# A change to a kernel

A Trainium2 kernel in Tile for eight cores. Each change is traced through the code before it is run; then its result is given, and at the end why.

## The inputs

From the reference program:

~~~python
kernel_name = 'mk_adaln_d2_jaxref_r4_b434e5'
~~~

The reference program's inputs, by name, type and shape, before any split over the cores:

~~~text
L0_attn_hidden_states: bfloat16 [4, 1024, 256]
L0_attn_Wq: bfloat16 [256, 256]
L0_attn_Wk_down: bfloat16 [64, 256]
L0_attn_Wv_down: bfloat16 [64, 256]
L0_attn_q_to_latent: bfloat16 [16, 16, 64]
L0_attn_v_up: bfloat16 [16, 64, 16]
L0_attn_Wout: bfloat16 [256, 256]
L0_ffn_Wr: bfloat16 [256, 16]
L0_ffn_br: bfloat16 [16]
L0_ffn_W1: bfloat16 [16, 256, 256]
L0_ffn_b1: bfloat16 [16, 256]
L0_ffn_g1: bfloat16 [16, 256]
L0_ffn_be1: bfloat16 [16, 256]
L0_ffn_W2: bfloat16 [16, 256, 256]
L0_ffn_b2: bfloat16 [16, 256]
L0_c: bfloat16 [4, 256]
L0_wmod: bfloat16 [256, 1536]
L1_attn_w_qkv: bfloat16 [768, 256]
L1_attn_w_proj: bfloat16 [256, 256]
L1_attn_b_proj: bfloat16 [256]
L1_attn_w_dwc: bfloat16 [256, 3]
L1_attn_b_dwc: bfloat16 [256]
L1_ffn_router_w: bfloat16 [256, 8]
L1_ffn_router_b: bfloat16 [8]
L1_ffn_expert_w: bfloat16 [8, 256, 256]
L1_ffn_expert_b: bfloat16 [8, 256]
L1_c: bfloat16 [4, 256]
L1_wmod: bfloat16 [256, 1536]
~~~

## The kernel

This version passes the check below. Parts that the changes do not touch are left out, as marked.

~~~python
import contextlib
import numpy as np
import ml_dtypes
import concourse.bass as bass
from concourse import mybir
from concourse.kernels.custom_comms.mesh import tile_mesh_allgather_device
BF = mybir.dt.bfloat16
F32 = mybir.dt.float32
I32 = mybir.dt.int32
ACTF = mybir.ActivationFunctionType
ALU = mybir.AluOpType
AX = mybir.AxisListType
GROUPS = [list(range(8))]
def input_shard_spec():
    pair = ("core_a", "core_b")
    return {
        "L0_attn_hidden_states": (pair, None, None),
        "L0_c": (pair, None),
        "L1_c": (pair, None),
    }
AFTER = (
    "t3 b0 t3 b0 t3 b0 t3 b0 b0 b0 b0 t3 b0 t3 b0 a1 a1 b0 b0 b0 b0 a1 b0 b0 a1 c1 b0 a1 flag a1 c1 b0 a1 c1 if b0 a1 "
    "b1 k0 b1 b1 b1 b1 b1 k0 b1 b1 b1 b1 k0 b1 b1 k0 b1 b1 k0 b1 k0 b1 b1").split()
def _const_tables():
    p = np.arange(128)
    i = np.arange(64)
    tab = np.zeros((2, 64, 192), np.float32)
    for c in range(2):
        tab[c, p[1:64], p[1:64]] = 1.0
        tab[c, 0, 64:128] = 1.0 - c
        tab[c, :, 128:192] = -1e30 * (i[None, :] < i[:, None])
        tab[c, 0, 128:192] = -1e30
    tab = np.concatenate([tab, tab], axis=1)
    com = np.zeros((128, 456), np.float32)
    com[:, 0:128] = np.eye(128)
    com[:, 128:256] = p[:, None] < p[None, :]
    com[:, 256:264] = p[:, None] // 16 == np.arange(8)[None, :]
    com[:, 264:328] = np.arange(1, 65)[None, :]
    com[:, 328:456] = 1.0
    den = np.zeros((128, 4, 128), np.float32)
    bcs = np.zeros((128, 4, 128), np.float32)
    for q in range(4):
        for hq in range(4):
            den[32 * hq + 16, q, 32 * hq + 8 * q:32 * hq + 8 * q + 8] = 1.0
            bcs[32 * hq + 8 * q, q, 32 * hq:32 * hq + 32] = 1.0
    com = np.concatenate([com, den.reshape(128, -1), bcs.reshape(128, -1)], axis=1)
    return tab.astype(ml_dtypes.bfloat16), com.astype(ml_dtypes.bfloat16)
def kernel(tc, ins, outs):
    nc = tc.nc
    out = outs[0]
    V, A, G, PE, SY = nc.vector, nc.scalar, nc.gpsimd, nc.tensor, nc.sync
    tab_np, com_np = _const_tables()
    tab_d = nc.inline_tensor(tab_np, name="parity_table")
    com_d = nc.inline_tensor(com_np, name="common_table")
    def after(inst, *firsts):
        for f in firsts:
            tc.add_manual_dep(inst.ins, f.ins.name, mybir.DependencyInfo(mybir.DependencyClass.NoSync, mybir.DependencyReason.DATA),
                              reason="keep the activation tables apart")
    with contextlib.ExitStack() as es:
        W = es.enter_context(tc.tile_pool(name="w", bufs=1))
        S = es.enter_context(tc.tile_pool(name="s", bufs=3))
        PS = es.enter_context(tc.tile_pool(name="ps", bufs=2, space=bass.MemoryType.PSUM))
        def pbig():
            return PS.tile([128, 2, 512], F32, name="pbig", tag="big", bufs=2)
        def pmid(name="pmid"):
            return PS.tile([128, 512], F32, name=name, tag="mid", bufs=2)
        def pacc(name="pacc"):
            return PS.tile([128, 512], F32, name=name, tag="acc", bufs=2)
        def bfv(ps):
            return ps.bitcast(BF)
        cT = W.tile([128, 2, 2], BF, name="cT")
        wmod = W.tile([128, 2, 2, 1536], BF, name="wmod")
        def load_c(eng, ly):
            eng.dma_start(out=cT[:, ly, :], in_=ins["L%d_c" % ly][0, :].rearrange("(c p) -> p c", p=128))
        def load_wmod(eng, ly, lo, hi):
            eng.dma_start(out=wmod[:, ly, :, lo:hi], in_=ins["L%d_wmod" % ly][:, lo:hi].rearrange("(c p) m -> p c m", p=128))
        pid = SY.partition_id()
        par = SY.snap(pid % 2)
        load_c(A, 0)
        com = W.tile([128, 1480], BF, name="com")
        A.dma_start(out=com[:, 0:456], in_=com_d[:, 0:456])
        load_wmod(A, 0, 0, 512)
        ident = com[:, 0:128]
        upper = com[:, 128:256]
        hmask = com[:, 256:264]
        iota1 = com[:, 264:328]
        ones = com[:, 328:456]
        densel = com[:, 456:968].rearrange("p (q x) -> p q x", q=4)
        bcsel = com[:, 968:1480].rearrange("p (q x) -> p q x", q=4)
        hid = ins["L0_attn_hidden_states"][0].rearrange("(j t c p) e -> c t p j e", t=2, c=2, p=64)
        xo = W.tile([128, 4, 256], BF, name="xo")
        xt = W.tile([128, 4, 256], BF, name="xt")
        for dst, pr in ((xo, par), (xt, 1 - par)):
            for t in range(2):
                SY.dma_start(out=dst[64 * t:64 * t + 64], in_=hid[bass.ds(pr, 1)][0, t])
        mask = W.tile([128, 192], BF, name="mask")
        SY.dma_start(out=mask[:], in_=tab_d[bass.ds(par, 1)][0])
        wk_nat = W.tile([128, 256], BF, name="wk_nat")
        A.dma_start(out=wk_nat[0:64, :], in_=ins["L0_attn_Wk_down"][:, :])
        A.dma_start(out=wk_nat[64:128, :], in_=ins["L0_attn_Wk_down"][:, :])
        wq_nat = W.tile([128, 2, 256], BF, name="wq_nat")
        A.dma_start(out=wq_nat[:], in_=ins["L0_attn_Wq"][:, :].rearrange("(c p) e -> p c e", p=128))
        q2l = W.tile([128, 2, 64], BF, name="q2l")
        A.dma_start(out=q2l[:], in_=ins["L0_attn_q_to_latent"][:, :, :].rearrange("(c h) d l -> (h d) c l", c=2))
        wv_nat = W.tile([64, 256], BF, name="wv_nat")
        SY.dma_start(out=wv_nat[:], in_=ins["L0_attn_Wv_down"][:, :])
        vup = W.tile([64, 16, 16], BF, name="vup")
        SY.dma_start(out=vup[:], in_=ins["L0_attn_v_up"][:, :, :].rearrange("h l d -> l h d"))
        SY.dma_start(out=com[:, 456:1480], in_=com_d[:, 456:1480])
        load_wmod(SY, 0, 512, 1536)
        wout_nat = W.tile([128, 2, 256], BF, name="wout_nat")
        SY.dma_start(out=wout_nat[:], in_=ins["L0_attn_Wout"][:, :].rearrange("(c p) e -> p c e", p=128))
        wr = W.tile([128, 2, 16], BF, name="wr")
        SY.dma_start(out=wr[:], in_=ins["L0_ffn_Wr"][:, :].rearrange("(c p) e -> p c e", p=128))
        brow = W.tile([128, 16], BF, name="brow")
        G.memset(brow[:], 0.0)
        SY.dma_start(out=brow[0:1, :], in_=ins["L0_ffn_br"][:].unsqueeze(0))
        b12 = W.tile([128, 3, 256], BF, name="b12")
        G.memset(b12[:], 0.0)
        SY.dma_start(out=b12[0:16, 0, :], in_=ins["L0_ffn_b1"][:, :])
        SY.dma_start(out=b12[0:16, 1, :], in_=ins["L0_ffn_b2"][:, :])
        SY.dma_start(out=b12[0:16, 2, :], in_=ins["L0_ffn_be1"][:, :])
        w1 = W.tile([128, 2, 16, 256], BF, name="w1")
        w2 = W.tile([128, 2, 16, 256], BF, name="w2")
        for wt, nm in ((w1, "L0_ffn_W1"), (w2, "L0_ffn_W2")):
            for e4 in range(4):
                es_ = slice(4 * e4, 4 * e4 + 4)
                for c in range(2):
                    SY.dma_start(out=wt[:, c, es_], in_=ins[nm][es_, 128 * c:128 * c + 128, :].rearrange("e p h -> p e h"))
        G1 = W.tile([128, 8, 256], BF, name="G1")
        for ei in range(2):
            SY.dma_start(out=G1[64 * ei:64 * ei + 64], in_=ins["L0_ffn_g1"][ei:16:2, :].unsqueeze(0).to_broadcast([64, 8, 256]))
        load_c(SY, 1)
        load_wmod(SY, 1, 0, 1536)
        wqkv_nat = W.tile([128, 6, 256], BF, name="wqkv_nat")
        SY.dma_start(out=wqkv_nat[:], in_=ins["L1_attn_w_qkv"][:, :].rearrange("(c p) e -> p c e", p=128))
        wp_nat = W.tile([128, 2, 256], BF, name="wp_nat")
        SY.dma_start(out=wp_nat[:], in_=ins["L1_attn_w_proj"][:, :].rearrange("(c p) e -> p c e", p=128))
        bprow = W.tile([1, 256], BF, name="bprow")
        SY.dma_start(out=bprow[:], in_=ins["L1_attn_b_proj"][:].unsqueeze(0))
        wdw = W.tile([128, 2, 3], BF, name="wdw")
        SY.dma_start(out=wdw[:], in_=ins["L1_attn_w_dwc"][:, :].rearrange("(c p) k -> p c k", p=128))
        bdw = W.tile([128, 2], BF, name="bdw")
        SY.dma_start(out=bdw[:], in_=ins["L1_attn_b_dwc"][:].rearrange("(c p) -> p c", p=128))
        rw = W.tile([128, 2, 8], BF, name="rw")
        SY.dma_start(out=rw[:], in_=ins["L1_ffn_router_w"][:, :].rearrange("(c p) e -> p c e", p=128))
        rbrow = W.tile([1, 8], BF, name="rbrow")
        SY.dma_start(out=rbrow[:], in_=ins["L1_ffn_router_b"][:].unsqueeze(0))
        we = W.tile([128, 2, 8, 256], BF, name="we")
        for c in range(2):
            SY.dma_start(out=we[:, c], in_=ins["L1_ffn_expert_w"][:, 128 * c:128 * c + 128, :].rearrange("e p h -> p e h"))
        eb = W.tile([8, 256], BF, name="eb")
        SY.dma_start(out=eb[:], in_=ins["L1_ffn_expert_b"][:, :])
        vid = V.partition_id()
        vpar = V.snap(vid % 2)
        vpeer = V.snap((vid // 2) * 2 + (1 - vpar))
        mhalf = W.tile([128, 16], F32, name="mhalf")
        G.memset(mhalf[:], -0.5)
        sel16 = W.tile([128, 16, 64], BF, name="sel16")
        iotaE = W.tile([128, 64, 16], BF, name="iotaE")
        last_pow = [None]
        def layernorm(xs, n, tag):
            st = S.tile([128, n, 6], F32, name="st" + tag, tag="st%d" % n)
            mv = S.tile([128, n, 2], F32, name="mv" + tag, tag="mv%d" % n)
            rs = S.tile([128, n], F32, name="rs" + tag, tag="rs%d" % n)
            for i, x in enumerate(xs):
                V.bn_stats(out=st[:, i, :], in_=x)
                V.bn_aggr(out=mv[:, i, :], in_=st[:, i, :])
            V.tensor_scalar(out=rs[:], in0=mv[:, :, 1], scalar1=1e-5, scalar2=None, op0=ALU.add)
            last_pow[0] = G.tensor_tensor(out=rs[:], in0=rs[:], in1=mhalf[:, 0:n], op=ALU.pow)
            return mv, rs
        def norm_apply(dst, x, mv, rs, i):
            V.tensor_scalar(out=dst, in0=x, scalar1=mv[:, i, 0:1], scalar2=rs[:, i:i + 1], op0=ALU.subtract, op1=ALU.mult)
        mods = W.tile([128, 2, 6, 2], F32, name="mods")
        sc = W.tile([128, 2, 2], BF, name="sc")
        gmod = W.tile([128, 2, 2, 2], F32, name="gmod")
        gbc = W.tile([128, 2, 256], F32, name="gbc")
        def silu_c(ly):
            th = S.tile([128, 2], F32, name="th")
            A.activation(out=th[:], in_=cT[:, ly, :], func=ACTF.Tanh, scale=0.5)
            V.tensor_scalar(out=th[:], in0=th[:], scalar1=1.0, scalar2=0.5, op0=ALU.add, op1=ALU.mult)
            V.tensor_tensor(out=sc[:, ly, :], in0=th[:], in1=cT[:, ly, :], op=ALU.mult)
        def mod_cols(ly, ks):
            pm = pmid("modp")
            for k in ks:
                for cc in range(2):
                    col = 2 * k + cc
                    for kc in range(2):
                        PE.matmul(pm[:, col:col + 1], lhsT=wmod[:, ly, kc, col * 128:(col + 1) * 128],
                                  rhs=sc[:, ly, kc:kc + 1], start=(kc == 0), stop=(kc == 1))
            k0 = ks[0]
            V.tensor_copy(out=mods[:, ly, k0:k0 + len(ks), :].rearrange("p a b -> p (a b)"), in_=pm[:, 2 * k0:2 * (k0 + len(ks))])
            for k in ks:
                if k in (1, 4):
                    V.tensor_scalar(out=mods[:, ly, k, :], in0=mods[:, ly, k, :], scalar1=1.0, scalar2=None, op0=ALU.add)
        def gate_vec(ly):
            src = mods[:, ly, 2:6:3, :]
            sg = S.tile([128, 2, 2], F32, name="sg")
            ab = S.tile([128, 2, 2], F32, name="ab")
            V.tensor_scalar(out=sg[:], in0=src, scalar1=0.0, scalar2=2.0, op0=ALU.is_ge, op1=ALU.mult)
            V.scalar_tensor_tensor(out=ab[:], in0=sg[:], scalar=-1.0, in1=src, op0=ALU.add, op1=ALU.mult)
            V.tensor_scalar(out=ab[:], in0=ab[:], scalar1=0.25, scalar2=None, op0=ALU.max)
            V.scalar_tensor_tensor(out=gmod[:, ly], in0=sg[:], scalar=-1.0, in1=ab[:], op0=ALU.add, op1=ALU.mult)
        def gate_rows(ly):
            hi = S.tile([128, 2], BF, name="ghi")
            lo = S.tile([128, 2], F32, name="glo")
            V.tensor_copy(out=hi[:], in_=gmod[:, ly, 1, :])
            V.tensor_tensor(out=lo[:], in0=gmod[:, ly, 1, :], in1=hi[:], op=ALU.subtract)
            dg = S.tile([128, 2, 2, 128], BF, name="dg", bufs=1)
# ... lines 210 to 221 left out
        AT_cm = tc.tile_pool(name="at", bufs=1)
        AT = AT_cm.__enter__()
        hT = AT.tile([128, 2, 8, 2, 64], BF, name="hT")
        def ln0(j):
# ... lines 226 to 228 left out
            for o, src in enumerate((xo, xt)):
                xn = S.tile([128, 256], BF, name="xn0", bufs=4)
# ... lines 231 to 238 left out
        bd = AT.tile([128, 2, 8, 64], BF, name="bd", tag="bdwos")
# ... lines 240 to 242 left out
        wkT = AT.tile([128, 2, 128], BF, name="wkT")
# ... lines 244 to 246 left out
        V.tensor_scalar(out=wkT[:], in0=bfv(pk)[:, 0:256].rearrange("p (a b) -> p a b", a=2), scalar1=0.125,
                        scalar2=None, op0=ALU.mult)
        wql = AT.tile([128, 2, 1024], BF, name="wql", tag="wqlpw")
# ... lines 250 to 258 left out
        wv = AT.tile([128, 2, 256], BF, name="wv")
# ... lines 260 to 266 left out
        kT = AT.tile([128, 8, 128], BF, name="kT")
        qT = AT.tile([128, 8, 512], BF, name="qT")
        vv = AT.tile([128, 8, 16, 32], BF, name="vv")
        G.memset(vv[:, :, :, 16:32], 0.0)
        G.memset(vv[:, :, :, 16:17], 1.0)
        def make_k(half):
            pk2 = pmid("pk2")
            for cc in range(2):
                PE.matmul(pk2[:], lhsT=wkT[:, cc, :], rhs=hT[:, cc, 4 * half:4 * half + 4].rearrange("p a b c -> p (a b c)"),
                          start=(cc == 0), stop=(cc == 1))
            V.tensor_copy(out=kT[:, 4 * half:4 * half + 4, :].rearrange("p a b -> p (a b)"), in_=pk2[:])
        def make_q(hp, eng):
            pq = pmid("pq")
            for cc in range(2):
                PE.matmul(pq[:].rearrange("p (a b) -> p a b", a=8), lhsT=wql[:, cc, hp * 128:(hp + 1) * 128],
                          rhs=hT[:, cc, :, 0, :], start=(cc == 0), stop=(cc == 1))
            if eng is A:
                A.copy(out=qT[:, hp, :], in_=pq[:])
            else:
                V.tensor_copy(out=qT[:, hp, :], in_=pq[:])
        def make_v(k, eng):
            pvv = pmid("pvv")
            for kk in range(2):
                for cc in range(2):
                    PE.matmul(pvv[:, kk * 256:(kk + 1) * 256], lhsT=hT[:, cc, k + kk].rearrange("p a b -> p (a b)"),
                              rhs=wv[:, cc, :], start=(cc == 0), stop=(cc == 1))
            o_ = vv[:, k:k + 2, :, 0:16]
            i_ = pvv[:].rearrange("p (k a b) -> p k a b", k=2, a=16)
            if eng is A:
                A.copy(out=o_, in_=i_)
            else:
                V.tensor_copy(out=o_, in_=i_)
        woT = AT.tile([128, 4, 256], BF, name="woT")
        wrs = W.tile([128, 2, 16], BF, name="wrs")
        rbias = W.tile([128, 16], F32, name="rbias")
        def small_weights():
            mod_cols(0, (2, 3, 4, 5))
            gate_vec(0)
            wos = AT.tile([128, 2, 512], BF, name="wos", tag="bdwos")
# ... lines 306 to 314 left out
            sbb = W.tile([128, 2, 128], BF, name="sbb")
# ... lines 316 to 331 left out
        x1 = W.tile([128, 4, 256], F32, name="x1")
        recs = AT.tile([128, 4, 128], BF, name="recs")
        g3 = W.tile([128, 10], F32, name="g3")
# ... lines 335 to 337 left out
        def spawn(gen, delay=0, prio=1, name=None):
            clock[1] += 1
            tasks.append([clock[0] + delay, prio, clock[1], gen, name])
        def advance(name, n=1):
            for t in [t for t in tasks if t[4] == name]:
                for _ in range(n):
                    try:
                        next(t[3])
                    except StopIteration:
                        tasks.remove(t)
                        return
# ... lines 349 to 378 left out
        def tile_tail(j, av):
            osb = S.tile([128, 4, 128], BF, name="osb", bufs=2)
# ... lines 381 to 384 left out
                PE.matmul(dnm[:, 0:128], lhsT=densel[:, q, :], rhs=osb[:, q, :], start=(q == 0), stop=(q == 3))
            rec = recs[:, j, :]
            with nc.allow_low_precision("bf16 reciprocal feeds a bf16 product"):
                V.reciprocal(out=rec, in_=dnm[:, 0:128])
            yield 2
            prb = pmid("prb").rearrange("p (q x) -> p q x", q=4)
            for q in range(4):
                PE.matmul(prb[:, q, :], lhsT=bcsel[:, q, :], rhs=rec, start=True, stop=True)
            hdT = S.tile([128, 4, 128], BF, name="hdT", bufs=2)
            V.tensor_tensor(out=hdT[:], in0=osb[:], in1=prb, op=ALU.mult)
            yield 1
            py = pmid("py")
            for q in range(4):
                PE.matmul(py[:, 0:256], lhsT=hdT[:, q, :], rhs=woT[:, q, :], start=(q == 0), stop=(q == 3))
            V.tensor_tensor(out=x1[:, j, :], in0=py[:, 0:256], in1=xo[:, j, :], op=ALU.add)
            bits = rec.bitcast(mybir.dt.int16)
            g, t = j // 2, j % 2
            if t == 0:
                xn2s[g] = AT.tile([128, 2, 256], BF, name="xn2", bufs=2)
                lgs[g] = S.tile([128, 2, 16], F32, name="lg", bufs=2)
            xn2, lg = xn2s[g], lgs[g]
            mv, rs = layernorm([x1[:, j, :]], 1, "b")
            norm_apply(xn2[:, t, :], x1[:, j, :], mv, rs, 0)
            yield 3
            ptx = pmid("ptx")
            for cc in range(2):
                PE.transpose(bfv(ptx)[:, cc * 128:(cc + 1) * 128], xn2[:, t, cc * 128:(cc + 1) * 128], ident)
            h2T = S.tile([128, 2, 128], BF, name="h2T")
            V.tensor_copy(out=h2T[:].rearrange("p a b -> p (a b)"), in_=bfv(ptx)[:, 0:256])
            yield 1
            plg = pmid("plg")
            for cc in range(2):
                PE.matmul(plg[:, 0:16], lhsT=h2T[:, cc, :], rhs=wrs[:, cc, :], start=(cc == 0), stop=(cc == 1))
            V.tensor_tensor(out=lg[:, t, :], in0=plg[:, 0:16], in1=rbias[:], op=ALU.add)
            V.tensor_reduce(out=g3[:, j:j + 1], in_=bits, axis=AX.X, op=ALU.max)
            V.tensor_reduce(out=g3[:, 4 + j:5 + j], in_=bits, axis=AX.X, op=ALU.min)
            if j == 1:
                spawn(ffn_a(0), 0, 1, "a0")
            yield 1
        units = []
        for j in range(4):
            nb = 2 * j + 2
            for q in range(4):
                items = []
                for hp in range(2):
                    blocks = list(range(nb)) if hp == 0 else [nb - 2, nb - 1] + list(range(nb - 2))
                    for k in blocks:
                        items.append((hp, k, 64 if k == nb - 1 else 128))
                chunks, cur, used = [], [], 0
                for it in items:
                    if used + it[2] > 512:
                        chunks.append(cur)
                        cur, used = [], 0
                    cur.append(it)
                    used += it[2]
                chunks.append(cur)
                units.append((j, q, chunks))
        last_exp, late = [None], [None]
        def attention():
            acc = {}
            for j, q, chunks in units:
                nb = 2 * j + 2
                if q == 0:
                    acc[j] = pacc("av").rearrange("p (q x) -> p q x", q=4)
                pos, place = 0, {}
                for ci, ch in enumerate(chunks):
                    if ci == 0:
                        while 4 * j + q >= 3 and 4 * j + q - 3 not in av_done:
                            clock[0] += 1
                            run_due(2)
                    yield (j, q, ci)
                    if ci == 0:
                        pt_ = AT.tile([128, 2, 2 * 960 + 64], BF, name="pt", bufs=3)
                    st = pbig()
                    n = 0
                    for hp, k, w_ in ch:
                        for hh in range(2):
                            PE.matmul(st[:, hh, n:n + w_], lhsT=kT[64 * hh:64 * hh + 64, k, :],
                                      rhs=qT[64 * hh:64 * hh + 64, 2 * q + hp, 128 * j + 128 - w_:128 * j + 128],
                                      start=True, stop=(k < nb - 2))
                        if k >= nb - 2:
                            for hh in range(2):
                                PE.matmul(st[:, hh, n:n + 64], lhsT=mask[64 * hh:64 * hh + 64, 0:128],
                                          rhs=mask[64 * hh:64 * hh + 64, 128:192], start=False, stop=True)
                        place[(hp, k)] = pos + n
                        n += w_
                    last_exp[0] = A.activation(out=pt_[:, :, pos:pos + n], in_=st[:, :, 0:n], func=ACTF.Exp)
                    pos += n
                spawn(unit_av(j, q, pt_, place, acc[j]), 2, 0, "u")
        F = AT
        x2 = W.tile([128, 4, 256], F32, name="x2")
        pmv = W.tile([128, 2, 2, 16], BF, name="pmv")
        fouts, touts, yas = {}, {}, {}
        def ffn_a(g):
            xn2, lg = xn2s[g], lgs[g]
            m8 = S.tile([128, 2, 8], F32, name="m8", bufs=2)
            for t in range(2):
                V.max(out=m8[:, t, :], in_=lg[:, t, :])
            sel = S.tile([128, 2, 16], BF, name="sel", bufs=2)
            V.tensor_tensor(out=sel[:], in0=lg[:], in1=m8[:, :, 1:2].to_broadcast([128, 2, 16]), op=ALU.is_ge)
            yield 2
            pcs = pmid("pcs")
            PE.matmul(pcs[:, 0:16], lhsT=upper, rhs=sel[:, 0, :], start=True, stop=True)
            PE.matmul(pcs[:, 16:32], lhsT=ones, rhs=sel[:, 0, :], start=True, stop=False)
            PE.matmul(pcs[:, 16:32], lhsT=upper, rhs=sel[:, 1, :], start=False, stop=True)
            dd = S.tile([128, 2], F32, name="dd", bufs=2)
            V.tensor_tensor(out=dd[:], in0=m8[:, :, 0], in1=m8[:, :, 1], op=ALU.subtract)
            tau = S.tile([128, 2], F32, name="tau", bufs=2)
            A.activation(out=tau[:], in_=dd[:], func=ACTF.Tanh, scale=0.5)
            V.scalar_tensor_tensor(out=pmv[:, g], in0=pcs[:, 0:32].rearrange("p (t e) -> p t e", t=2), scalar=1.0, in1=sel[:],
                                   op0=ALU.add, op1=ALU.mult)
            Pm = F.tile([128, 2, 64, 16], BF, name="Pm", bufs=1)
            Pw = F.tile([128, 2, 64, 16], BF, name="Pw", tag="wqlpw", bufs=1)
            for t in range(2):
                V.tensor_tensor(out=Pm[:, t], in0=iotaE[:], in1=pmv[:, g, t:t + 1, :].to_broadcast([128, 64, 16]), op=ALU.is_equal)
            yield 3
            w2g = S.tile([128, 2], F32, name="w2g", bufs=2)
            V.tensor_scalar(out=w2g[:], in0=tau[:], scalar1=-0.5, scalar2=0.5, op0=ALU.mult, op1=ALU.add)
            eq1 = S.tile([128, 2, 16], F32, name="eq1", bufs=2)
            V.tensor_tensor(out=eq1[:], in0=lg[:], in1=m8[:, :, 0:1].to_broadcast([128, 2, 16]), op=ALU.is_ge)
            V.tensor_tensor(out=eq1[:], in0=eq1[:], in1=tau[:].unsqueeze(2).to_broadcast([128, 2, 16]), op=ALU.mult)
            wgt = S.tile([128, 2, 16], BF, name="wgt", bufs=2)
            wgf = S.tile([128, 2, 16], F32, name="wgf", bufs=2)
            V.tensor_tensor(out=wgf[:], in0=sel[:], in1=w2g[:].unsqueeze(2).to_broadcast([128, 2, 16]), op=ALU.mult)
            V.tensor_tensor(out=wgt[:], in0=wgf[:], in1=eq1[:], op=ALU.add)
            wgT0 = F.tile([16, 256], BF, name="wgT0", bufs=2)
            xg = F.tile([128, 2, 16, 64], BF, name="xg", bufs=1)
            z = F.tile([128, 8, 256], BF, name="z", bufs=2)
            dr = F.tile([128, 8, 128], BF, name="dr", bufs=2)
            PT = F.tile([128, 8, 2, 128], BF, name="PT", bufs=2)
            fouts[g] = (z, PT, dr, wgT0, xg)
            touts[g] = (PT, wgT0, wgt, Pw)
            if g == 0:
                spawn(ffn_t(0), 2, 1, "c0")
            for half in range(2):
                for cc in range(2):
                    pg = pmid("pg")
                    for t in range(2):
                        PE.matmul(pg[:], lhsT=xn2[:, t, cc * 128:(cc + 1) * 128],
                                  rhs=Pm[:, t, :, 8 * half:8 * half + 8].rearrange("p s e -> p e s"), start=(t == 0), stop=(t == 1))
                    src = pg[:].rearrange("p (a b) -> p a b", a=8)
                    if cc == 0 or g == 0:
                        V.tensor_scalar(out=xg[:, cc, 8 * half:8 * half + 8, :], in0=src, scalar1=mods[:, 0, 4, cc:cc + 1],
                                        scalar2=mods[:, 0, 3, cc:cc + 1], op0=ALU.mult, op1=ALU.add)
                    else:
                        A.activation(out=xg[:, cc, 8 * half:8 * half + 8, :], in_=src, func=ACTF.Identity,
                                     scale=mods[:, 0, 4, cc:cc + 1], bias=mods[:, 0, 3, cc:cc + 1])
                for t in range(2):
                    if t == half:
                        V.tensor_tensor(out=Pw[:, t], in0=Pm[:, t], in1=wgt[:, t:t + 1, :].to_broadcast([128, 64, 16]), op=ALU.mult)
                yield 1
            V.tensor_reduce(out=g3[:, 8 + g:9 + g], in_=pmv[:, g].rearrange("p a b -> p (a b)"), axis=AX.X, op=ALU.max)
            for p2 in range(4):
                ph = pmid("ph")
                for q in range(2):
                    PE.matmul(ph[:, q * 256:(q + 1) * 256], lhsT=sel16[:, 4 * p2 + 2 * q:4 * p2 + 2 * q + 2, :].rearrange("p a b -> p (a b)"),
                              rhs=b12[:, 0, :], start=(q == 0), stop=False, skip_group_check=True)
                    for cc in range(2):
                        for ei in range(2):
                            e = 4 * p2 + 2 * q + ei
                            o_ = ph[64 * ei:64 * ei + 64, q * 256:(q + 1) * 256]
                            PE.matmul(o_, lhsT=xg[:, cc, e, :], rhs=w1[:, cc, e, :], start=False, stop=(cc == 1),
                                      tile_position=(0, 64 * ei), skip_group_check=True)
                mv, rs = layernorm([ph[:, 0:256], ph[:, 256:512]], 2, "c")
                for q in range(2):
                    zi = V.scalar_tensor_tensor(out=z[:, 2 * p2 + q, :], in0=ph[:, q * 256:(q + 1) * 256], scalar=mv[:, q, 0:1],
                                           in1=G1[:, 2 * p2 + q, :], op0=ALU.subtract, op1=ALU.mult)
                    G.tensor_tensor(out=dr[:, 2 * p2 + q, :], in0=ident, in1=rs[:, q:q + 1].to_broadcast([128, 128]), op=ALU.mult)
                if g == 1:
                    late[0] = zi
                yield 1
            yield 1
        def ffn_t(g):
            PT, wgT0, wgt, Pw = touts[g]
            pgt = (pacc if g else pmid)("pgt")
            for t in range(2):
                PE.transpose(bfv(pgt)[0:16, 128 * t:128 * t + 128], wgt[:, t, :], ident)
            A.copy(out=wgT0[:], in_=bfv(pgt)[0:16, 0:256])
            yield 1
            for hf in range(2):
                ptp = (pacc if g else pmid)("ptp")
                for pr in range(4):
                    for t in range(2):
                        o_ = (pr * 2 + t) * 128
                        for ei in range(2):
                            PE.transpose(bfv(ptp)[64 * ei:64 * ei + 64, o_:o_ + 128], Pw[:, t, :, 8 * hf + 2 * pr + ei], ident,
                                         tile_position=(0, 64 * ei))
                if g == 1:
                    A.copy(out=PT[:, 4 * hf:4 * hf + 4].rearrange("p a b c -> p (a b c)"), in_=bfv(ptp)[:, 0:1024])
                else:
                    V.tensor_copy(out=PT[:, 4 * hf:4 * hf + 4].rearrange("p a b c -> p (a b c)"), in_=bfv(ptp)[:, 0:1024])
                yield 1
        def ffn_b(g):
            z, PT, dr, wgT0, _ = fouts[g]
            yb_ = []
            pzs, as_, yes = {}, {}, {}
            def first(p2):
                pzs[p2] = pbig()
                pz = pzs[p2][:, 0, :]
                pzv = pz.rearrange("p (q c x) -> p q c x", q=2, c=2)
                for q in range(2):
                    p_ = 2 * p2 + q
                    for cc in range(2):
                        PE.matmul(pzv[:, q, cc, :], lhsT=b12[:, 2, cc * 128:(cc + 1) * 128],
                                  rhs=sel16[:, 2 * p_:2 * p_ + 2, :].rearrange("p a b -> p (a b)"), start=True, stop=False)
                        PE.matmul(pzv[:, q, cc, :], lhsT=z[:, p_, cc * 128:(cc + 1) * 128], rhs=dr[:, p_, :], start=False, stop=True)
                as_[p2] = S.tile([128, 2, 2, 2, 64], BF, name="a")
                gl = A.activation(out=as_[p2][:].rearrange("p q c e x -> p (q c e x)"), in_=pz, func=ACTF.Gelu)
                after(gl, last_exp[0])
            def second(p2, q):
                pzz = pzs[p2]
                for cc in range(2):
                    for ei in range(2):
                        PE.matmul(pzz[64 * ei:64 * ei + 64, 1, q * 256:(q + 1) * 256], lhsT=as_[p2][:, q, cc, ei, :],
                                  rhs=w2[:, cc, 4 * p2 + 2 * q + ei, :], start=(cc == 0), stop=(cc == 1),
                                  tile_position=(0, 64 * ei), skip_group_check=True)
                if q == 0:
                    return
                yes[p2] = S.tile([128, 2, 256], BF, name="ye")
                A.copy(out=yes[p2][:].rearrange("p a b -> p (a b)"), in_=pzz[:, 1, :])
            def third(p2):
                if p2 == 0:
                    yb_.append(pacc("ya"))
                    yas[g] = yb_[0]
                ya = yb_[0]
                if p2 == 0:
                    for t in range(2):
                        PE.matmul(ya[:, t * 256:(t + 1) * 256], lhsT=wgT0[:, 128 * t:128 * t + 128], rhs=b12[0:16, 1, :],
                                  start=(t == 0), stop=False, skip_group_check=True)
                for q in range(2):
                    for t in range(2):
                        PE.matmul(ya[:, t * 256:(t + 1) * 256], lhsT=PT[:, 2 * p2 + q, t, :], rhs=yes[p2][:, q, :],
                                  start=False, stop=(p2 == 3 and q == 1), skip_group_check=True)
            for f, *p2 in ((first, 0), (first, 1), (second, 0, 0), (second, 0, 1), (second, 1, 0), (second, 1, 1), (third, 0),
                           (first, 2), (third, 1), (first, 3), (second, 2, 0), (second, 2, 1), (second, 3, 0), (second, 3, 1),
                           (third, 2), (third, 3)):
                f(*p2)
                yield 1
            ya = yb_[0]
            for t in range(2):
                tmp = S.tile([128, 256], F32, name="ytmp", bufs=2)
                o_ = V.tensor_tensor(out=tmp[:], in0=ya[:, 256 * t:256 * t + 256], in1=gbc[:, 0, :], op=ALU.mult)
                if late[0] is not None:
                    after(o_, late[0])
                V.tensor_tensor(out=x2[:, 2 * g + t, :], in0=tmp[:], in1=x1[:, 2 * g + t, :], op=ALU.add)
            yield 1
        fli = W.tile([1, 1], I32, name="fli")
        def guard_flag():
            bad = W.tile([128, 10], BF, name="bad")
            V.tensor_scalar(out=bad[:, 0:4], in0=g3[:, 0:4], scalar1=16256.0 + 80 * 128, scalar2=None, op0=ALU.is_gt)
            V.tensor_scalar(out=bad[:, 4:8], in0=g3[:, 4:8], scalar1=16256.0 - 80 * 128, scalar2=None, op0=ALU.is_lt)
            V.tensor_scalar(out=bad[:, 8:10], in0=g3[:, 8:10], scalar1=64.5, scalar2=None, op0=ALU.is_gt)
            pfl = pmid("pfl")
            PE.matmul(pfl[0:1, 0:10], lhsT=ones[:, 0:1], rhs=bad[:], start=True, stop=True)
            fl = W.tile([1, 1], F32, name="fl")
            V.tensor_reduce(out=fl[:], in_=pfl[0:1, 0:10], axis=AX.X, op=ALU.add)
            V.tensor_copy(out=fli[:], in_=fl[:])
        def guard_if():
            flv = nc.values_load(fli[0:1, 0:1], min_val=0, max_val=1280)
            with tc.If(flv > 0):
                guarded_layer0()
        def guarded_layer0():
            cut = AT.tile([128, 2, 2 * 960 + 64], BF, name="gcut", tag="pt", bufs=3)
            cutv = cut[:].rearrange("p a b -> p (a b)")[:, 0:1792]
            G.memset(cutv[:, 0:1024], 0.0)
            G.memset(cutv[:, 1024:1792], -1e30)
            G.memset(cutv[0:64, 896:1024], -1e30)
            pdg = pmid("gdg")
            for t in range(2):
                PE.matmul(pdg[64 * t:64 * t + 64, 0:128], lhsT=mask[0:64, 128:192], rhs=mask[0:64, 0:128], start=True, stop=True,
                          tile_position=(0, 64 * t))
                V.tensor_copy(out=cutv[64 * t:64 * t + 64, 768 + 128 * t:896 + 128 * t], in_=pdg[64 * t:64 * t + 64, 0:128])
            wk = AT.tile([128, 2, 2 * 960 + 64], BF, name="gwk", tag="pt", bufs=3)
            wk2 = AT.tile([128, 2, 2 * 960 + 64], BF, name="gwk2", tag="pt", bufs=3)
            sm = wk[:].bitcast(F32).rearrange("p a b -> p (a b)")[:, 0:1024]
            pr, prT = wk2[:, 0, 0:1024], wk2[:, 1, 0:1024]
            acc = F.tile([128, 4, 256], F32, name="gacc", tag="PT", bufs=2)
            h2f = F.tile([128, 2, 512], BF, name="h2f", tag="Pm", bufs=1)
            zb = F.tile([128, 8, 128], BF, name="gzb", tag="dr", bufs=2)
            zf = F.tile([128, 8, 256], BF, name="gzf", tag="z", bufs=2)[:].bitcast(F32).rearrange("p a b -> p (a b)")
            gt = zf[:, 0:64].rearrange("p (a b) -> p a b", a=4)
            op = S.tile([128, 16, 32], BF, name="gop", tag="ye")
            G.memset(op[:], 0.0)
            qh = zb[:, 0, :]
            vh = zb[:, 1:3, :].rearrange("p x y -> p (x y)").rearrange("p (a b c) -> p a b c", a=2, b=8)
            sc2 = zf[:, 64:68]
            hdT = S.tile([128, 4, 128], BF, name="ghdT", tag="hdT", bufs=2)
            h2T = S.tile([128, 2, 128], BF, name="gh2T", tag="h2T")
            xs = zf[:, 320:832].rearrange("p (a b) -> p a b", a=2)
            xn = AT.tile([128, 2, 256], BF, name="gxn", tag="xn2", bufs=2)
            lg = zf[:, 128:144]
            m8 = zf[:, 160:168]
            dd = zf[:, 192:194]
            with tc.For_i(0, 4, 1) as j:
                with tc.For_i(0, 8, 1) as hp:
                    V.tensor_copy(out=qh, in_=qT[:, bass.ds(hp, 1), bass.ds(j * 128, 128)].rearrange("p a b -> p (a b)"))
                    for hh in range(2):
                        V.tensor_copy(out=vh[:, hh], in_=vv[:, :, bass.ds(hp * 2 + hh, 1), 0:16].rearrange("p k a b -> p k (a b)"))
                    for hh in range(2):
                        hr = slice(64 * hh, 64 * hh + 64)
                        st = pbig()
                        for x in range(2):
                            PE.matmul(st[:, x, :], lhsT=qh[hr, :], rhs=kT[hr, 4 * x:4 * x + 4, :].rearrange("p a b -> p (a b)"),
                                      start=True, stop=True)
                        V.tensor_tensor(out=sm, in0=st[:].rearrange("p a b -> p (a b)"), in1=cutv[:, bass.ds(768 - j * 256, 1024)], op=ALU.add)
                        V.tensor_reduce(out=sc2[:, hh:hh + 1], in_=sm, axis=AX.X, op=ALU.max, negate=True)
                        A.activation(out=pr, in_=sm, func=ACTF.Exp, bias=sc2[:, hh:hh + 1], accum_out=sc2[:, 2 + hh:3 + hh])
                        ptr = pmid("gptr")
# ... lines 693 to 723 left out
                V.tensor_tensor(out=lg, in0=plg[:, 0:16], in1=rbias[:], op=ALU.add)
                V.max(out=m8, in_=lg)
                V.tensor_tensor(out=dd[:, 0:1], in0=m8[:, 0:1], in1=m8[:, 1:2], op=ALU.subtract)
                A.activation(out=dd[:, 0:1], in_=dd[:, 0:1], func=ACTF.Tanh, scale=0.5)
# ... lines 728 to 737 left out
            with tc.For_i(0, 16, 1) as e:
                for i, nm in enumerate(("b1", "g1", "be1", "b2")):
                    SY.dma_start(out=rv[:, i, :], in_=ins["L0_ffn_" + nm][bass.ds(e, 1), :].to_broadcast([128, 256]))
                V.tensor_copy(out=w1e, in_=w1[:, :, bass.ds(e, 1), :].rearrange("p c a b -> p c (a b)"))
# ... lines 742 to 744 left out
                for j in range(4):
# ... lines 746 to 753 left out
                    zz = S.tile([128, 2, 256], BF, name="gzz", tag="ye")
# ... lines 755 to 758 left out
                    ga = S.tile([128, 2, 128], BF, name="gga", tag="h2T")
# ... lines 760 to 772 left out
        def l1_alloc():
            E = W.tile([128, 6144], BF, name="l1e", tag="wmod")
            l1t["hh1"] = E[:, 0:1024].rearrange("p (c x) -> p c x", c=2)
            l1t["xn"] = E[:, 1024:2048].rearrange("p (j x) -> p j x", j=4)
            l1t["v1"] = E[:, 2048:3136].rearrange("p (j a b) -> p j a b", j=4, a=16)
            l1t["kn"] = E[:, 3136:4160].rearrange("p (j a b) -> p j a b", j=4, a=16)
            l1t[0] = E[:].bitcast(F32)[:, 2080:2848].rearrange("p (a b) -> p a b", a=3)
            l1t[1] = W.tile([128, 3, 256], F32, name="l1s", tag="wqkv_nat")
            l1t["kvp"] = pacc("kvp")
            G.memset(l1t["v1"][:, :, :, 16:17], 1.0)
        def l1_group(g):
# ... lines 784 to 800 left out
            for t in range(2):
# ... lines 802 to 805 left out
                r, r2, k3 = l1t[t][:, 0, :], l1t[t][:, 1, :], l1t[t][:, 2, :]
                V.tensor_scalar(out=r, in0=pkv[:, 0:256], scalar1=0.0, scalar2=1e-6, op0=ALU.max, op1=ALU.add)
                A.activation(out=r2, in_=r, func=ACTF.Square)
                A.copy(out=l1t["v1"][:, j, :, 0:16], in_=pkv[:, 256:512].rearrange("p (a b) -> p a b", a=16))
                V.tensor_tensor(out=k3, in0=r, in1=r2, op=ALU.mult)
                ks = S.tile([128, 16], F32, name="ks")
                V.tensor_reduce(out=ks[:], in_=k3.rearrange("p (a b) -> p a b", a=16), axis=AX.X, op=ALU.add)
                kr = S.tile([128, 16], F32, name="kr")
                V.reciprocal(out=kr[:], in_=ks[:])
# ... lines 815 to 824 left out
        wqT = W.tile([128, 2, 768], BF, name="wqT")
        wps = W.tile([128, 3, 2, 256], BF, name="wps")
        bias_bc = W.tile([128, 256], F32, name="bias_bc")
        def l1_weights():
# ... lines 829 to 842 left out
            wsc = W.tile([128, 2, 3], F32, name="wsc")
            V.tensor_copy(out=wsc[:], in_=wdw[:])
            V.tensor_scalar(out=wsc[:, :, 1], in0=wsc[:, :, 1], scalar1=1.0, scalar2=None, op0=ALU.add)
            wpg = W.tile([128, 2, 256], BF, name="wpg")
            for oc in range(2):
                G.tensor_scalar(out=wpg[:, oc, :], in0=wp_nat[:, oc, :], scalar1=gmod[:, 1, 0, oc:oc + 1], scalar2=None, op0=ALU.mult)
            wpT = W.tile([128, 2, 256], BF, name="wpT")
# ... lines 850 to 858 left out
            bdb = W.tile([128, 2, 128], BF, name="bdb")
            V.tensor_copy(out=bdb[:], in_=bdw[:].unsqueeze(2).to_broadcast([128, 2, 128]))
            bpc = W.tile([128, 2], F32, name="bpc")
# ... lines 862 to 865 left out
            dgb = W.tile([128, 2, 128], BF, name="dgb")
# ... lines 867 to 877 left out
        with tc.manual_schedule(engines={mybir.EngineType.PE}):
# ... lines 879 to 905 left out
            for name in ("a0", "c0"):
                while any(t[4] == name for t in tasks):
                    advance(name)
            spawn(ffn_b(0), name="b0")
            makers = {"a1": lambda: ffn_a(1), "b1": lambda: ffn_b(1), "c1": lambda: ffn_t(1), "k0": lambda: l1_group(0)}
            for step in AFTER:
                if step == "flag":
                    guard_flag()
                elif step == "if":
                    guard_if()
                else:
                    if step in makers:
                        spawn(makers.pop(step)(), name=step)
                    advance(step)
            for name in ("t3", "l", "b0", "a1", "c1", "k0", "b1"):
                while any(t[4] == name for t in tasks):
                    advance(name)
        AT_cm.__exit__(None, None, None)
        F2 = es.enter_context(tc.tile_pool(name="f", bufs=1, reuse_waits="tile"))
        S2 = es.enter_context(tc.tile_pool(name="s2", bufs=3, reuse_waits="tile"))
        hh1, kvp = l1t["hh1"], l1t["kvp"]
        x2b = F2.tile([128, 4, 256], F32, name="x2b")
        def add_bias(j):
            return G.tensor_tensor(out=x2b[:, j, :], in0=x2[:, j, :], in1=bias_bc[:], op=ALU.add)
# ... lines 930 to 934 left out
        halo = F2.tile([128, 2, 2, 8], BF, name="halo")
        V.tensor_copy(out=halo[:], in_=hh1.rearrange("p c (w x) -> p c x w", x=64)[:, :, 0:64:63, :])
        halos = F2.tile([128, 8, 32], BF, name="halos")
# ... lines 938 to 940 left out
        r3 = F2.tile([128, 2, 528], BF, name="r3")
# ... lines 942 to 947 left out
        kvm = F2.tile([128, 2, 8, 17], F32, name="kvm")
        V.tensor_tensor(out=kvm[:], in0=kvp[:, 0:272].rearrange("p (h a b) -> p h a b", h=2, a=8),
                        in1=hmask.unsqueeze(1).unsqueeze(3).to_broadcast([128, 2, 8, 17]), op=ALU.mult)
        kvc = F2.tile([128, 2, 17], F32, name="kvc")
        V.tensor_reduce(out=kvc[:], in_=kvm[:].rearrange("p h a b -> p h b a"), axis=AX.X, op=ALU.add)
        kvs = F2.tile([128, 8, 34], F32, name="kvs")
        tile_mesh_allgather_device(tc, kvs[:], kvc[:].rearrange("p a b -> p (a b)"), "R p f -> S p R f", replica_groups=GROUPS)
        for oc in range(2):
            r = S2.tile([128, 512], F32, name="r", tag="f512a", bufs=2)
            r2 = S2.tile([128, 512], F32, name="r2", tag="f512b", bufs=2)
            V.tensor_scalar(out=r[:], in0=pq[:, oc, :], scalar1=0.0, scalar2=1e-6, op0=ALU.max, op1=ALU.add)
            A.activation(out=r2[:], in_=r[:], func=ACTF.Square)
            V.tensor_tensor(out=r3[:, oc, 0:512], in0=r[:], in1=r2[:], op=ALU.mult)
        hx = F2.tile([128, 2, 16], BF, name="hx")
        V.tensor_copy(out=hx[:].rearrange("p a b -> p (a b)"), in_=halos[:, bass.ds(vpeer, 1), :].rearrange("p a b -> p (a b)"))
# ... lines 963 to 967 left out
        rx = S.tile([128, 2, 16], F32, name="rx", bufs=1)
        V.tensor_scalar(out=rx[:], in0=pqx[:, 0:32].rearrange("p (a b) -> p a b", a=2), scalar1=0.0, scalar2=1e-6,
                        op0=ALU.max, op1=ALU.add)
        rx2 = S.tile([128, 2, 16], F32, name="rx2", bufs=1)
        V.tensor_tensor(out=rx2[:], in0=rx[:], in1=rx[:], op=ALU.mult)
        V.tensor_tensor(out=r3[:, :, 512:528], in0=rx[:], in1=rx2[:], op=ALU.mult)
        kvt = F2.tile([128, 2, 17], F32, name="kvt")
        V.tensor_tensor(out=kvt[:].rearrange("p a b -> p (a b)"), in0=kvc[:].rearrange("p a b -> p (a b)"),
                        in1=kvs[:, bass.ds(vpeer, 1), :].rearrange("p a b -> p (a b)"), op=ALU.add)
        kvb = F2.tile([128, 2, 8, 17], BF, name="kvb")
        V.tensor_scalar(out=kvt[:, :, 16], in0=kvt[:, :, 16], scalar1=1e-6, scalar2=None, op0=ALU.add)
        V.tensor_tensor(out=kvb[:], in0=kvt[:].unsqueeze(2).to_broadcast([128, 2, 8, 17]),
                        in1=hmask.unsqueeze(1).unsqueeze(3).to_broadcast([128, 2, 8, 17]), op=ALU.mult)
        oo = F2.tile([128, 2, 8, 66], BF, name="oo")
        ox = F2.tile([128, 2, 2, 9], BF, name="ox")
        G.memset(ox[:], 0.0)
        def ratio_nd(lo, n, m):
            pn = pbig()
            for t in range(m):
                for hc in range(2):
                    PE.matmul(pn[0:n, t, 136 * hc:136 * hc + 136], lhsT=r3[:, hc, lo + t * 128:lo + t * 128 + n],
                              rhs=kvb[:, hc].rearrange("p a b -> p (a b)"), start=True, stop=True)
            return pn
        def ratio_div(pn, n, m):
            pnv = pn[0:n, 0:m, 0:272].rearrange("p t (h b) -> p t h b", h=16)
            dnr = S2.tile([128, 2, 16], F32, name="dnr")
            V.reciprocal(out=dnr[0:n, 0:m], in_=pnv[:, :, :, 16])
            ot = S2.tile([128, 2, 16, 16], BF, name="ot")
            V.tensor_tensor(out=ot[0:n, 0:m], in0=pnv[:, :, :, 0:16],
                            in1=dnr[0:n, 0:m].unsqueeze(3).to_broadcast([n, m, 16, 16]), op=ALU.mult)
            return ot
        def ratio_t(ot, n, m):
            pto = pmid("pto")
            tv = bfv(pto)[:, 0:512].rearrange("p (h t x) -> p h t x", h=2, t=2)
            for t in range(m):
                otf = ot[0:n, t].rearrange("p a b -> p (a b)")
                for hc in range(2):
                    PE.transpose(tv[:, hc, t, 0:n], otf[:, 128 * hc:128 * hc + 128], ident[0:n, 0:n])
            return tv
# ... lines 1007 to 1012 left out
        V.tensor_copy(out=ox[:, :, 0, 0:8], in_=tx[:, :, 0, 0:8])
        V.tensor_copy(out=ox[:, :, 1, 1:9], in_=tx[:, :, 0, 8:16])
        V.tensor_copy(out=oo[:, :, :, 65], in_=ox[:, :, 0, bass.ds(vpar, 8)])
        V.tensor_copy(out=oo[:, :, :, 0], in_=ox[:, :, 1, bass.ds(vpar, 8)])
# ... lines 1017 to 1026 left out
        x3 = F2.tile([128, 4, 256], F32, name="x3")
        h4T = F2.tile([128, 2, 512], BF, name="h4T")
        wgT = F2.tile([8, 512], BF, name="wgT")
        ob = F2.tile([128, 4, 256], BF, name="ob")
        every = [F2.tile([128, 8, 256], BF, name="every%d" % j) for j in range(4)]
        ov = out[:, :, :].rearrange("b (j t c p) e -> j t p b c e", t=2, c=2, p=64)
        xn4s, msks, gates = {}, {}, {}
        def conv(hf):
# ... lines 1035 to 1045 left out
            xn4s[hf] = S2.tile([128, 2, 256], BF, name="xn4", bufs=2)
            for t in range(2):
                norm_apply(xn4s[hf][:, t, :], x3[:, 2 * hf + t, :], mv, rs, t)
        def route_t(hf):
            hs_ = slice(256 * hf, 256 * hf + 256)
            ptx = pmid("ptx")
            tv = bfv(ptx)[:, 0:512].rearrange("p (c x) -> p c x", c=2)
            for t in range(2):
                for cc in range(2):
                    PE.transpose(tv[:, cc, 128 * t:128 * t + 128], xn4s[hf][:, t, cc * 128:(cc + 1) * 128], ident)
            A.activation(out=h4T[:, 0, hs_], in_=tv[:, 0, :], func=ACTF.Identity, scale=mods[:, 1, 4, 0:1], bias=mods[:, 1, 3, 0:1])
            V.tensor_scalar(out=h4T[:, 1, hs_], in0=tv[:, 1, :], scalar1=mods[:, 1, 4, 1:2], scalar2=mods[:, 1, 3, 1:2],
                            op0=ALU.mult, op1=ALU.add)
        def route(hf):
# ... lines 1060 to 1066 left out
            mx = S.tile([128, 2], F32, name="mx", bufs=2)
            V.tensor_reduce(out=mx[:], in_=lgv, axis=AX.X, op=ALU.max)
            msk = S.tile([128, 2, 8], BF, name="msk", bufs=2)
            V.tensor_tensor(out=msk[:], in0=lgv, in1=mx[:].unsqueeze(2).to_broadcast([128, 2, 8]), op=ALU.is_ge)
            l0 = S.tile([128, 2, 8], F32, name="l0", bufs=2)
            V.tensor_tensor(out=l0[:], in0=lgv, in1=mx[:].unsqueeze(2).to_broadcast([128, 2, 8]), op=ALU.subtract)
            ex = S.tile([128, 2, 8], F32, name="ex", bufs=2)
            A.activation(out=ex[:], in_=l0[:], func=ACTF.Exp)
            sm = S.tile([128, 2], F32, name="sm", bufs=2)
            V.tensor_reduce(out=sm[:], in_=ex[:], axis=AX.X, op=ALU.add)
            gate = S.tile([128, 2], F32, name="gate", bufs=2)
            V.reciprocal(out=gate[:], in_=sm[:])
            msks[hf], gates[hf] = msk, gate
        def mask_rows(hf):
            pwt = pmid("pwt1")
            for t in range(2):
                PE.transpose(bfv(pwt)[0:8, t * 128:(t + 1) * 128], msks[hf][:, t, :], ident)
            V.tensor_copy(out=wgT[:, 256 * hf:256 * hf + 256], in_=bfv(pwt)[0:8, 0:256])
        def pick(hf, e2):
# ... lines 1086 to 1090 left out
            wb = S2.tile([128, 2, 256], BF, name="wb")
            A.copy(out=wb[:], in_=pb.rearrange("p a t x -> p a (t x)"))
            hs = S2.tile([128, 2, 2, 256], BF, name="hs")
# ... lines 1094 to 1097 left out
        def apply(hf, e2, hs, yb):
            for ei in range(2):
                for t in range(2):
                    for cc in range(2):
                        PE.matmul(yb[:, t * 256:(t + 1) * 256], lhsT=hs[:, ei, cc, t * 128:(t + 1) * 128], rhs=we[:, cc, 2 * e2 + ei, :],
                                  start=(e2 == 0 and ei == 0 and t == 0 and cc == 0), stop=False, skip_group_check=True)
        cc_ = es.enter_context(tc.collective(replica_groups=GROUPS, shared_outs=[e_[:] for e_ in every], sems=4))
        def finish(hf, yb):
# ... lines 1106 to 1108 left out
            tmp = S2.tile([128, 2, 256], F32, name="ytmp", bufs=2)
# ... lines 1110 to 1149 left out
~~~

## The check

Each version is built for the chip and then run in the instruction-level simulator with its race detector on. The run must end, and the outputs must be finite and agree with the reference within bounds. A version can fail by a data race, a semaphore race, a deadlock, NaN or inf, wrong values, a read of memory that it has not written, or a refusal by the build. The simulator fills memory that was never written with NaN and refuses most reads of bytes that still belong to an earlier tile. Tile gives a tile its slot at its first write; tiles of one tag take their slots in the order in which the code first writes them, while other ready work may be reordered; a deadlock over slots is found when the kernel is built. The race detector takes semaphore waits and drains, with what follows from them, as order. Queue order serves between TensorE's matmuls and transposes, except in the row-tile case below; on another engine it does not order a compute instruction's write after an earlier compute instruction's read, whatever the distance. It also counts as data races, when nothing orders them, two engines on one PSUM bank and 32-partition quadrant, reads included; two matmuls from different row tiles of one tiling mode into one bank and quadrant; and two Pool instructions in which different Q7 cores both read or both write the same 16 partitions, the cores being counted from each operand's start partition. A wait on an engine's compute instruction covers its earlier compute instructions. Most reads of SBUF or PSUM bytes last written under another tensor's name are refused, padding included.

## Change 1, to the kernel above

~~~diff
--- before.py
+++ after.py
@@ -19,8 +19,8 @@
         "L1_c": (pair, None),
     }
 AFTER = (
-    "t3 b0 t3 b0 t3 b0 t3 b0 b0 b0 b0 t3 b0 t3 b0 a1 a1 b0 b0 b0 b0 a1 b0 b0 a1 c1 b0 a1 flag a1 c1 b0 a1 c1 if b0 a1 "
-    "b1 k0 b1 b1 b1 b1 b1 k0 b1 b1 b1 b1 k0 b1 b1 k0 b1 b1 k0 b1 k0 b1 b1").split()
+    "t3 b0 t3 b0 t3 b0 t3 b0 b0 b0 b0 t3 b0 t3 b0 a1 a1 b0 b0 b0 b0 a1 b0 b0 a1 c1 flag a1 b0 a1 c1 if "
+    "b1 a1 c1 a1 b0 b1 k0 b1 b1 k0 b1 b1 k0 b1 k0 b1 b1 b1 b1 b1 k0 b1 b1 k0 b1 b1 b1").split()
 def _const_tables():
     p = np.arange(128)
     i = np.arange(64)
@@ -532,8 +532,9 @@
                 for t in range(2):
                     if t == half:
                         V.tensor_tensor(out=Pw[:, t], in0=Pm[:, t], in1=wgt[:, t:t + 1, :].to_broadcast([128, 64, 16]), op=ALU.mult)
+                if half == 1:
+                    V.tensor_reduce(out=g3[:, 8 + g:9 + g], in_=pmv[:, g].rearrange("p a b -> p (a b)"), axis=AX.X, op=ALU.max)
                 yield 1
-            V.tensor_reduce(out=g3[:, 8 + g:9 + g], in_=pmv[:, g].rearrange("p a b -> p (a b)"), axis=AX.X, op=ALU.max)
             for p2 in range(4):
                 ph = pmid("ph")
                 for q in range(2):
~~~

### Trace

1. Hunk 1 reorders the `AFTER` tokens: `b0` drops from 18 to 17 entries, `flag` and `if` come earlier relative to `b0` and `a1`, and `b1`/`k0` interleave differently. It touches the order in which tags `big`, `mid`, `acc`, `PT`, `z`, `dr` and `ye` are used, and `x2`, `g3`. Hunk 2 moves the reduction into `g3[:, 8 + g:9 + g]` from after the half loop to its second trip, before that trip's `yield 1`.

2. Does `guard_flag` still see `g3[:, 9]`? `ffn_a` has segments: 1 to `yield 2`, 2 to `yield 3`, 3 and 4 the halves, 5 to 8 the `p2` trips. Formerly the reduce sat in segment 5, and `flag` followed the fifth `a1`. Now `flag` follows `a1 a1 … a1 … a1 c1`, the fourth, and segment 4 holds the reduce under `if half == 1`. Column 8 was written by `a0`, which is drained before the list starts. Columns 0 to 7 come from `tile_tail`, whose six `t3` tokens stay in place before `flag`. The moved operand is SBUF bf16 `pmv`, written in segment 1; legal on VectorE. Closed.

3. How far is `b0` at `if`? `ffn_b` has 16 function steps and a 17th for `x2`. Counting tokens: 4 with the first `t3`s, 7, 9, 13 after `a1 a1`, 15 after the next `a1`, 16 after `flag a1`. So at `if` step 16, `third(3)`, is issued and step 17 is not. Formerly 17 were issued. The late step comes after `b1 a1 c1 a1`.

4. Can the guard's tiles wait on something later in the fixed PE order? `gacc` is third in tag `PT` (bufs=2) and needs PT of group 0 released; its last reader is `third(3)`, step 16, before `if`. PT of group 1 is first written in `c1` segment 2, also before `if`. `gzf` and `gzb` need `z` and `dr` of group 0, last read in `first(3)`, step 10; the group 1 tiles are first written in `a1` segment 5. `h2f` needs `Pm` of group 1, last read in segment 4. `gop` and `gzz` use `ye`, whose readers end at step 16. Closed by those positions.

5. Tag `acc`, bufs=2: ya0 now holds a slot until step 17, after `c1` segment 3. The others go pgt, ptp(hf 0), ptp(hf 1) through the second slot; each is freed by its own `A.copy`, which needs no later PE work. Then ya1 is first written at `b1` 7, after step 17. `kvp` can take the other slot. The printed guard lines use only `pbig` and `pmid`; whether its omitted lines use `pacc` cannot be seen.

6. `b1` 1 now precedes `a1` 7 and 8. `first(0)` reads `z[:, 0:2]` and `dr[:, 0:2]`, written at `p2 = 0`, `a1` segment 5. `first(1)` at `b1` 2 needs entries 2 and 3, from segment 6. `third(0)` at `b1` 7 needs PT and `wgT0`, complete after `c1` 3. Closed for the last trip too: `first(3)` at `b1` 10 needs segment 8, already issued.

7. Tag `big`, bufs=2: pzs[3] of group 0 is freed at step 14, so `b1` 1 and 2 take both slots. `k0` 1 follows `b1` 2 with both held until `b1` 4. If its segment opened a `pbig`, PE order would deadlock. Formerly `k0` 1 ran with one slot free, so the old order does not settle this. Lines 784 to 800 are left out; the printed part reads `pkv[:, 256:512]`, a one-bank shape. `k0` 2 follows `b1` 4, with pzs[0] freed; 3 and 4 have both free; 5 follows `b1` 12 with one free; 6 follows 14 with both free.

8. Does `k0` read `x2[:, 0:2]` before it is written? Step 17 of `b0` stands before the first `k0`. Its `after(o_, late[0])` names the last `zi`, from `a1` 8, already traced, so the edge points backwards. Closed.

9. If the guard runs, `tmp + x1` now follows it into `x2` for group 0. What it stores at the end is left out (760 to 772); for group 1 `b1` already wrote `x2` after it. The value matters only when `flv > 0`.

10. PSUM bits: the interleaved matmuls of `a1`, `b1` and `c1` write separate tiles, and two live PSUM tiles never share a bank; the Trainium skill (PSUM page) confines a `first_mm` clear to the bank written. Tiles on different banks cannot disturb each other's groups. Closed.

11. Weighed: no printed line gives a certain fault. The riskiest new access is ya0 read after the If, closed by the second `acc` slot cycling through `A.copy`. Residual risks are a hidden `pbig` in `k0` 1 or two hidden `pacc` tiles in the guard, both deadlocks; after them, wrong values if the guard is taken. The forecast is that the version passes.

Verdict before the run: it passes the check (chance of passing: 77 in 100).

### Result

The version passed the check.

## Why change 1 passed

A near version read memory that it had not written, or went out of bounds:

~~~text
concourse.bass_interp.WorkerFailure: Worker process crashed during simulation: 1 (exit code 1), 2 (exit code 1), 3 (exit code 1), 4 (exit code 1), 5 (exit code 1), 6 (exit code 1), 7 (exit code 1), 8 (exit code 1)
Worker 1 raised RuntimeError: Attempt to read data for sbuf tensor g3_329 (id: 74) accessed memory that's partially uninitialized
(The other workers' errors are in this exception's `raised`, and on stderr.)
~~~

From that version to this one:

~~~diff
--- before.py
+++ after.py
@@ -533,6 +533,7 @@
                     if t == half:
                         V.tensor_tensor(out=Pw[:, t], in0=Pm[:, t], in1=wgt[:, t:t + 1, :].to_broadcast([128, 64, 16]), op=ALU.mult)
+                if half == 1:
+                    V.tensor_reduce(out=g3[:, 8 + g:9 + g], in_=pmv[:, g].rearrange("p a b -> p (a b)"), axis=AX.X, op=ALU.max)
                 yield 1
-            V.tensor_reduce(out=g3[:, 8 + g:9 + g], in_=pmv[:, g].rearrange("p a b -> p (a b)"), axis=AX.X, op=ALU.max)
             for p2 in range(4):
                 ph = pmid("ph")
~~~

The easiest place to break was `flag`. `AFTER` now puts it after four `a1` tokens; formerly it stood after five. Advance 4 of `ffn_a(1)` is the trip `half == 1`; advance 5 is the first `p2` trip. `guard_flag` reads `g3[:, 8:10]`, and for `g == 1` column 9 has one printed writer before that read, the `V.tensor_reduce` into `g3[:, 8 + g:9 + g]`. Under `if half == 1:`, before that trip's `yield 1`, it is traced in advance 4, ahead of `flag`. Its source `pmv[:, g]` dates from advance 2, between `yield 2` and `yield 3`.

In the near version the same reduce stood after the half loop, so it ran in advance 5, after `flag`. Column 8 had been written by the drained `a0`, so the read was only partly unwritten, matching "g3_329 ... partially uninitialized". The message names the tensor, not the column; column 9 follows from the hunk, because only the place of this reduce differs between the two versions and column 8 is written before `flag` in both. In the kernel before the change, the fifth `a1` before `flag` protected the late reduce.

The deciding rule comes from the code and the message: the generators fix program order, Tile makes a read wait for writes traced earlier, not for a write traced after it, and the simulator refuses most reads of unwritten bytes.

On a chip. No chip run of this version is shown, and a pass in the simulator leaves that open.

The trace in hindsight. The forecast was right. Step 2 decided it: four `a1` tokens before `flag`, the reduce in segment 4, column 8 from `a0`. Recounted: 17 `b0`, 16 of them before `if`; `b1` 2 before the first `k0`, 12 before the fifth. One detail of step 2 is false: `pmv` is written after `yield 2`, in segment 2, not in segment 1. Segment 2 still precedes the reduce in segment 4, so the step's conclusion holds. Step 11 ranks `ya0` as the riskiest access, while the near run failed at the read step 2 had closed. Step 2's claim that six `t3` finish columns 0 to 7 leans on left-out lines of `tile_tail`. Steps 5 and 7 left hidden `pacc` and `pbig` use open; the result settles that no slot deadlock arises. Step 9's taken guard stays open, since no run is shown to take it.

To carry over. When tokens that advance generators are reordered, count the `yield`s to find which advance writes each column that a moved reader takes, and check that this advance still precedes the reader.
